# A change to a kernel

A Trainium2 kernel in Tile. Each change is traced through the code before it is run; then its result is given, and at the end why.

## The inputs

From the reference program:

~~~python
kernel_name = 'mk_conv_attn_hybrid_d2_conv_nchw96_e6d9df'
~~~

The reference program's inputs, by name, type and shape:

~~~text
x: float32 [8, 96, 64, 64]
L0_conv_norm_w: float32 [96]
L0_conv_norm_b: float32 [96]
L0_conv_in_proj_w: float32 [384, 96]
L0_conv_in_proj_b: float32 [384]
L0_conv_conv_w: float32 [192, 1, 3, 3]
L0_conv_conv_b: float32 [192]
L0_conv_x_proj_w: float32 [4, 38, 192]
L0_conv_dt_proj_w: float32 [4, 192, 6]
L0_conv_dt_proj_b: float32 [4, 192]
L0_conv_A_log: float32 [4, 192, 16]
L0_conv_Ds: float32 [4, 192]
L0_conv_out_norm_w: float32 [192]
L0_conv_out_norm_b: float32 [192]
L0_conv_out_proj_w: float32 [96, 192]
L0_conv_out_proj_b: float32 [96]
L1_attn_Wqkv: float32 [96, 288]
L1_attn_bqkv: float32 [288]
L1_attn_Wff: float32 [96, 96]
L1_attn_bff: float32 [96]
L1_ffn_W1: float32 [384, 96]
L1_ffn_b1: float32 [384]
L1_ffn_W2: float32 [96, 384]
L1_ffn_b2: float32 [96]
~~~

## The kernel

This version passes the check below.

~~~python
from contextlib import ExitStack
import numpy as np
import concourse.bass as bass
import concourse.tile as tile
from concourse import mybir
from concourse._compat import with_exitstack
from concourse.masks import make_identity
F32 = mybir.dt.float32
F16 = mybir.dt.float16
BF16 = mybir.dt.bfloat16
F8 = mybir.dt.float8e5
AF = mybir.ActivationFunctionType
ALU = mybir.AluOpType
PSUM = bass.MemoryType.PSUM
DRAM = bass.MemoryType.DRAM
DIM = 96
DI = 192
NS = 16
RK = 6
KD = 4
HH = 64
L = HH * HH
F = 512
NCH = L // F
ROWS = F // HH
HID = 384
TC = 128
NT = L // TC
NR = 4
NI = 12
SEG = TC + 1
W6 = 6 * SEG
HQ = TC // 4
LOGEXP = "natural_log_exp_and_others"
@with_exitstack
def vss_attn_ffn(ctx: ExitStack, tc: tile.TileContext, a: dict):
    nc = tc.nc
    x, out = a["x"], a["out"]
    npair = x.shape[0] // 2
    const = ctx.enter_context(tc.tile_pool(name="const", bufs=1))
    dram = ctx.enter_context(tc.tile_pool(name="scratch", bufs=2, space=DRAM))
    def load(name, shape, dtype=F32, part=None):
        t = const.tile(shape, dtype, name=f"c_{name}")
        nc.sync.dma_start(t if part is None else t[part], a[name])
        return t
    nc.scalar.preload_act_table_set(LOGEXP)
    ident = const.tile([128, 128], F32, name="ident")
    make_identity(nc, ident)
    eps5 = const.tile([128, 1], F32, name="eps5")
    nc.vector.memset(eps5, 1e-5)
    gmat = load("gmat", [DIM, DIM])
    c96 = load("c96", [DIM, DIM])
    j96 = load("j96", [DIM, DIM])
    hmask = load("hmask", [DIM, DIM])
    j192 = const.tile([DIM, DIM], F32, name="j192")
    nc.sync.dma_start(j192, a["j192"][0:DIM, 0, 0:DIM])
    c192 = const.tile([DIM, 2, DIM], F32, name="c192")
    nc.sync.dma_start(c192[:, 0], a["c192"][0:DIM, 0, 0:DIM])
    nc.vector.tensor_scalar(c192[:, 1], j192, -1.0, None, ALU.mult)
    nw = load("nw", [DIM, 1])
    nb = load("nb", [DIM, 1])
    winT = load("winT", [DIM, 2 * DI])
    inb = const.tile([128, 2], F32, name="inb")
    nc.sync.dma_start(inb, a["inb"][:, 0])
    convw = load("convw", [128, 2, 9])
    convb = load("convb", [128, 2])
    dtb = load("dtb", [128, KD, 2])
    xw = const.tile([128, KD, 3, 76], F32, name="xw")
    dtw = const.tile([128, KD, 3, 128], F32, name="dtw")
    for k in range(KD):
        nc.sync.dma_start(xw[:, k, :, 0:32], a["xw"][k, :, 0, :, 0:32])
        nc.sync.dma_start(xw[:, k, :, 32:64], a["xw"][k, :, 1, :, 0:32])
        nc.sync.dma_start(xw[:, k, :, 64:76], a["xw"][k, :, 0, :, 32:44])
        nc.sync.dma_start(dtw[64:76, k], a["dtw"][k])
    def cut(name, v, *rest):
        t = const.tile([DIM, 2, *rest], F32, name=f"c_{name}")
        nc.sync.dma_start(t[:, 0], v[0:DIM, 0])
        nc.sync.dma_start(t[0:32, 1], v[DIM:128, 0])
        nc.sync.dma_start(t[32:DIM, 1], v[0:64, 1])
        return t
    ds = cut("ds", a["ds"], KD)
    onw = cut("onw", a["onw"].unsqueeze(2), 1)
    onb = cut("onb", a["onb"].unsqueeze(2), 1)
    woT = cut("woT", a["woT"], DIM)
    inz = cut("inz", a["inb"][:, 1].unsqueeze(2), 1)
    outb = load("outb", [DIM, 1])
    wkv = load("wkv", [DIM + 1, 2 * DIM])
    wqT = load("wqT", [DIM, DIM + 1])
    wff = load("wff", [DIM, DIM])
    bff = load("bff", [DIM + 1, DIM], part=slice(DIM, DIM + 1))
    dsum = const.tile([DIM, 2], F32, name="dsum")
    nc.vector.tensor_reduce(dsum, ds, mybir.AxisListType.X, ALU.add)
    ad = dram.tile([KD, DI, NS], F32, name="ad", bufs=1)
    awd = dram.tile([KD, 128, 16, 128], F32, name="awd", bufs=1)
    with tc.tile_pool(name="aprep", bufs=1) as wp:
        am = wp.tile([128, KD, 2, NS], F32, name="am")
        nc.sync.dma_start(am, a["alog"])
        nc.scalar.activation(am, am, AF.Exp)
        nc.vector.tensor_scalar(am, am, -1.0, None, ALU.mult)
        for k in range(KD):
            nc.sync.dma_start(ad[k, 0:128], am[:, k, 0])
            nc.sync.dma_start(ad[k, 128:DI], am[0:64, k, 1])
        for k in range(KD):
            aw = wp.tile([128, 16, 128], F32, name="awp", bufs=4)
            nc.gpsimd.memset(aw, 0.0)
            for m in range(8):
                for r in range(NR):
                    c0 = 48 * (m % 4) + NI * r
                    t = aw[4 * m + r :: 32, r::4, NS * m : NS * m + NS]
                    v = ad[k, c0 : c0 + NI].rearrange("(q e) n -> q e n", e=3)
                    nc.sync.dma_start(t[:, 0:3], v)
                    nc.sync.dma_start(t[0::2, 3], v[1::2, 0])
            nc.sync.dma_start(awd[k], aw)
    w1q = const.tile([DIM, HID], F8, name="w1q")
    w2q = const.tile([128, 3, DIM], F8, name="w2q")
    b1q = const.tile([128, 3], F32, name="b1q")
    b2q = const.tile([DIM, 1], F32, name="b2q")
    with tc.tile_pool(name="wprep", bufs=1) as wp:
        w1 = wp.tile([DIM, HID], F32, name="w1")
        nc.sync.dma_start(w1, a["w1T"])
        nc.vector.tensor_copy(w1q, w1, saturate=False)
        w2 = wp.tile([128, 3, DIM], F32, name="w2")
        nc.sync.dma_start(w2, a["w2T"])
        nc.vector.tensor_copy(w2q, w2, saturate=False)
        b1 = wp.tile([128, 3], F32, name="b1")
        nc.sync.dma_start(b1, a["b1"])
        b18 = wp.tile([128, 3], F8, name="b18")
        nc.vector.tensor_copy(b18, b1, saturate=False)
        nc.vector.tensor_copy(b1q, b18)
        b2 = wp.tile([DIM, 1], F32, name="b2")
        nc.sync.dma_start(b2, a["b2"])
        b28 = wp.tile([DIM, 1], F8, name="b28")
        nc.vector.tensor_copy(b28, b2, saturate=False)
        nc.vector.tensor_copy(b2q, b28)
    def half(T):
        return 1 if T == 2 else 0
    def front(pair, xi, zs, ybuf):
        with ExitStack() as st:
            p1 = st.enter_context(tc.tile_pool(name="p1", bufs=1))
            tmp = st.enter_context(tc.tile_pool(name="p1t", bufs=2))
            ps = st.enter_context(tc.tile_pool(name="p1ps", bufs=4, space=PSUM))
            diag = p1.tile([128, 2, 9, 128], F32, name="diag")
            for j in range(2):
                for t in range(9):
                    nc.vector.tensor_scalar(
                        diag[:, j, t, :], ident, convw[:, j, t : t + 1], None, ALU.mult
                    )
            pad = [t.rearrange("p (h w) -> p h w", w=HH + 2) for t in ybuf]
            for t in ybuf:
                nc.gpsimd.memset(t, 0.0)
            xts = []
            for b in range(2):
                xt = p1.tile([DIM, L], F32, name="xt", bufs=2)
                xts.append(xt)
                nc.sync.dma_start(xt, x[2 * pair + b])
                bst = tmp.tile([DIM, NCH, 6], F32, name="bst")
                for c in range(NCH):
                    nc.vector.bn_stats(bst[:, c, :], xt[:, bass.ts(c, F)])
                mv = tmp.tile([DIM, 2], F32, name="mv")
                nc.vector.bn_aggr(mv, bst.rearrange("p c s -> p (c s)"))
                gps = ps.tile([128, F], F32, name="gps", tag="ps")
                nc.tensor.matmul(gps[:DIM, 0:1], gmat, mv[:, 0:1], start=True, stop=True)
                gm = tmp.tile([DIM, 1], F32, name="gm")
                nc.vector.tensor_copy(gm, gps[:DIM, 0:1])
                gd = tmp.tile([DIM, 1], F32, name="gd")
                nc.vector.tensor_tensor(gd, mv[:, 0:1], gm, ALU.subtract)
                gv = tmp.tile([DIM, 1], F32, name="gv")
                nc.vector.scalar_tensor_tensor(gv, gd, gd, mv[:, 1:2], ALU.mult, ALU.add)
                vps = ps.tile([128, F], F32, name="vps", tag="ps")
                nc.tensor.matmul(vps[:DIM, 0:1], gmat, gv, start=True, stop=True)
                gr = tmp.tile([DIM, 1], F32, name="gr")
                nc.scalar.activation(gr, vps[:DIM, 0:1], AF.Ln, bias=eps5[:DIM])
                nc.scalar.activation(gr, gr, AF.Exp, scale=-0.5)
                nc.vector.tensor_scalar(xt, xt, gm, gr, ALU.subtract, ALU.mult)
                for c in range(NCH):
                    cs = bass.ts(c, F)
                    cps = ps.tile([128, F], F32, name="cps", tag="ps")
                    nc.tensor.matmul(cps[:DIM], c96, xt[:, cs], start=True, stop=True)
                    sq = tmp.tile([DIM, F], F32, name="sq")
                    nc.scalar.activation(sq, cps[:DIM], AF.Square)
                    vp = ps.tile([128, F], F32, name="vp", tag="ps")
                    nc.tensor.matmul(vp[:DIM], j96, sq, start=True, stop=True)
                    rs = tmp.tile([DIM, F], F32, name="rs")
                    nc.scalar.activation(rs, vp[:DIM], AF.Ln, bias=eps5[:DIM])
                    nc.scalar.activation(rs, rs, AF.Exp, scale=-0.5)
                    nc.vector.tensor_tensor(xt[:, cs], cps[:DIM], rs, ALU.mult)
                    nc.vector.tensor_scalar(xt[:, cs], xt[:, cs], nw, nb, ALU.mult, ALU.add)
            for b in range(2):
                xt = xts[b]
                lo = slice(64 * b, 64 * b + 64)
                for c in range(NCH):
                    cs = bass.ts(c, F)
                    r0 = c * ROWS
                    pm = ps.tile([128, F], F32, name="pm", tag="ps")
                    nc.tensor.matmul(pm, winT[:, 0:128], xt[:, cs], start=True, stop=True)
                    pl = ps.tile([128, F], F32, name="pl", tag="ps")
                    nc.tensor.matmul(pl[lo], winT[:, 128:DI], xt[:, cs], start=True, stop=True)
                    nc.scalar.activation(
                        pad[b][:, r0 + 1 : r0 + 1 + ROWS, 1 : HH + 1],
                        pm.rearrange("p (h w) -> p h w", w=HH),
                        AF.Identity, bias=inb[:, 0:1],
                    )
                    nc.scalar.activation(
                        pad[2][lo, r0 + 1 : r0 + 1 + ROWS, 1 : HH + 1],
                        pl[lo].rearrange("p (h w) -> p h w", w=HH),
                        AF.Identity, bias=inb[lo, 1:2],
                    )
                    zt = tmp.tile([DIM, 2, F], F32, name="zt")
                    for g in range(2):
                        pz = ps.tile([128, F], F32, name="pz", tag="ps")
                        nc.tensor.matmul(
                            pz[:DIM], winT[:, DI + g * DIM : DI + (g + 1) * DIM], xt[:, cs],
                            start=True, stop=True,
                        )
                        nc.scalar.activation(
                            zt[:, g], pz[:DIM], AF.Silu, bias=inz[:, g]
                        )
                    nc.sync.dma_start(zs[b, :, :, cs].rearrange("g p l -> p g l"), zt)
            for T in range(3):
                for c in range(NCH):
                    r0 = c * ROWS
                    pc = ps.tile([128, F], F32, name="pc", tag="ps")
                    for t in range(9):
                        dy, dx = divmod(t, 3)
                        nc.tensor.matmul(
                            pc, diag[:, half(T), t, :],
                            pad[T][:, r0 + dy : r0 + dy + ROWS, dx : dx + HH],
                            start=(t == 0), stop=(t == 8),
                        )
                    nc.scalar.activation(
                        xi[T][:, bass.ts(c, F)], pc, AF.Silu, bias=convb[:, half(T) : half(T) + 1]
                    )
    def spread(dst, T, src):
        if T < 2:
            nc.sync.dma_start(dst(DI * T, 128), src)
        else:
            for b in range(2):
                nc.sync.dma_start(dst(DI * b + 128, 64), src[64 * b : 64 * b + 64])
    def prepare(xi, us, dl, du, bs, cs_):
        with ExitStack() as st:
            tmp = st.enter_context(tc.tile_pool(name="p2", bufs=3))
            ps = st.enter_context(tc.tile_pool(name="p2ps", bufs=3, space=PSUM))
            pd = st.enter_context(tc.tile_pool(name="p2pd", bufs=4, space=PSUM))
            for T in range(3):
                spread(lambda o, n: us[o : o + n], T, xi[T])
            dlv = dl.rearrange("k c s r i t -> k c (s r i) t")
            duv = du.rearrange("k c s r i t -> k c (s r i) t")
            for o in range(2):
                for c in range(NCH):
                    cs = bass.ts(c, F)
                    if o == 0:
                        u = [t[:, cs] for t in xi]
                    else:
                        u = []
                        for T in range(3):
                            ut = tmp.tile([128, F], F32, name=f"u{T}", bufs=2)
                            nc.gpsimd.tensor_copy(
                                ut.rearrange("p (w h) -> p w h", h=HH),
                                xi[T].rearrange("p (h w) -> p w h", w=HH)[:, bass.ts(c, ROWS), :],
                            )
                            u.append(ut)
                    for k in (o, o + 2):
                        pt = ps.tile([128, F], F32, name="pt")
                        for T in range(3):
                            nc.tensor.matmul(
                                pt[:76], xw[:, k, T], u[T], start=(T == 0), stop=(T == 2)
                            )
                        S = tmp.tile([128, F], F32, name="S")
                        nc.scalar.activation(S[:76], pt[:76], AF.Copy)
                        nc.sync.dma_start(bs[k, :, cs], S[0:32])
                        nc.sync.dma_start(cs_[k, :, cs], S[32:64])
                        for T in range(3):
                            pq = pd.tile([128, F], F32, name="pq")
                            nc.tensor.matmul(
                                pq, dtw[64:76, k, T], S[64:76], start=True, stop=True
                            )
                            d = tmp.tile([128, F], F32, name="delta")
                            nc.scalar.activation(
                                d, pq, AF.Softplus, bias=dtb[:, k, half(T) : half(T) + 1]
                            )
                            q = tmp.tile([128, F], F32, name="du")
                            nc.vector.tensor_tensor(q, d, u[T], ALU.mult)
                            j = slice(c * F // TC, (c + 1) * F // TC)
                            for v, t in ((dlv, d), (duv, q)):
                                spread(
                                    lambda o, n: v[k, j, o : o + n].rearrange("j p t -> p j t"),
                                    T, t.rearrange("p (j t) -> p j t", t=TC),
                                )
            nc.scalar.preload_act_table_set(LOGEXP)
    def scan(dl, du, bs, cs_, ys):
        with ExitStack() as st:
            st.enter_context(tc.manual_schedule())
            one = st.enter_context(tc.tile_pool(name="s1", bufs=1))
            wk = st.enter_context(tc.tile_pool(name="s2", bufs=2))
            ring = st.enter_context(tc.tile_pool(name="s4", bufs=4))
            pp = st.enter_context(tc.tile_pool(name="sps", bufs=1, space=PSUM))
            da = [pp.tile([128, 2 * F], F32, name=f"da{i}") for i in range(3)]
            yp = [pp.tile([128, F], F32, name=f"yp{i}") for i in range(2)]
            cw = [one.tile([128, 8, TC], F32, name=f"cw{i}") for i in range(3)]
            for t in da + yp:
                nc.vector.memset(t, 0.0)
            for t in cw:
                nc.vector.memset(t, 0.0)
            steps = []
            for k in range(KD):
                order = range(NT) if k < 2 else range(NT - 1, -1, -1)
                steps += [(k, c, i == 0) for i, c in enumerate(order)]
            N = len(steps)
            aw, dm, bt, dut, dbu, hs, yev = {}, {}, {}, {}, {}, {}, {}
            def load(s):
                if s >= N:
                    return
                k, c, first = steps[s]
                ts = bass.ts(c, TC)
                if first:
                    aw[k] = wk.tile([128, 16, 128], F32, name="aw")
                    nc.sync.dma_start(aw[k], awd[k])
                dm[s] = wk.tile([128, 4, TC], F32, name="dm")
                v = dl[k, c].rearrange("s r (q e) t -> q (s r) e t", q=4)
                nc.sync.dma_start(
                    dm[s][:, 0:3].rearrange("p e t -> p (e t)"),
                    v.rearrange("q p e t -> q p (e t)"),
                )
                for q in (0, 2):
                    nc.sync.dma_start(dm[s][32 * q : 32 * q + 32, 3], v[q + 1, :, 0])
                bt[s] = wk.tile([128, TC], F32, name="bt")
                for b in range(2):
                    nc.sync.dma_start(
                        bt[s][64 * b : 64 * b + 64],
                        bs[k, NS * b : NS * b + NS, ts].unsqueeze(0).to_broadcast([4, NS, TC]),
                    )
                for m in range(8):
                    b = m // 4
                    nc.sync.dma_start(
                        cw[s % 3][NS * m : NS * m + NS, m, :], cs_[k, NS * b : NS * b + NS, ts]
                    )
            def fetch(g):
                if g >= 4 * N:
                    return
                k, c, _ = steps[g // 4]
                dut[g] = ring.tile([128, NI, TC], F32, name="dut")
                nc.sync.dma_start(
                    dut[g],
                    du[k, c, :, g % 4].rearrange("s i t -> s (i t)").unsqueeze(1)
                    .to_broadcast([8, NS, NI * TC]),
                )
            def segs(t, back):
                o = 1 if back else 0
                return t[:, o : o + NI * SEG].rearrange("p (i u) -> p i u", u=SEG)
            def times(t):
                return t[:, 0 : NI * SEG].rearrange("p (i u) -> p i u", u=SEG)[:, :, 1:]
            def drive(g):
                if g >= 4 * N:
                    return
                s, r = divmod(g, 4)
                k, c, first = steps[s]
                back = k >= 2
                t = wk.tile([128, NI * SEG + 1], F32, name="dbu")
                start = segs(t, back)[:, :, TC if back else 0]
                if first:
                    nc.gpsimd.memset(start, 0.0)
                else:
                    nc.gpsimd.tensor_copy(
                        start, times(hs[s - 1][:, :, r])[:, :, 0 if back else TC - 1]
                    )
                nc.gpsimd.tensor_tensor(
                    times(t), dut.pop(g),
                    bt[s].unsqueeze(1).to_broadcast([128, NI, TC]), ALU.mult,
                )
                dbu[g] = t
            def decay(p):
                if p >= 8 * N:
                    return
                s, v = divmod(p, 8)
                r, hf = divmod(v, 2)
                k = steps[s][0]
                t = da[p % 3]
                cut = F - 3 * SEG - 1
                for e, u, x0, x1 in (
                    (0, 0, 0, TC), (4, 1, 0, TC), (1, 0, 0, TC), (5, 1, 0, TC), (2, 0, 0, TC),
                    (3, 1, cut, TC), (3, 0, 0, cut),
                ):
                    q, ii = 2 * hf + u, e - 3 * u
                    lo = e * SEG + 1
                    nc.tensor.matmul(
                        t[:, lo + x0 : lo + x1], aw[k][32 * q : 32 * q + 32, 4 * ii + r, :],
                        dm[s][32 * q : 32 * q + 32, ii, x0:x1], start=True, stop=True,
                    )
                e = t[:, 0:W6].rearrange("p (i u) -> p i u", u=SEG)[:, :, 1:]
                nc.scalar.activation(e, e, AF.Exp)
            def run(p):
                s, v = divmod(p, 8)
                r, hf = divmod(v, 2)
                if v == 0:
                    hs[s] = wk.tile([128, NI * SEG + 1, NR], F32, name="h")
                o = 1 if steps[s][0] >= 2 else 0
                d = slice(None, None, -1) if o else slice(None)
                w = slice(W6 * hf + o, W6 * hf + o + W6)
                nc.vector.tensor_tensor_scan(
                    hs[s][:, w, r][:, d], da[p % 3][:, o : o + W6][:, d],
                    dbu[4 * s + r][:, w][:, d], 0.0, ALU.mult, ALU.add,
                )
            def sums(s, f):
                if f == 0:
                    yev[s] = wk.tile([128, HQ, 48], F32, name="yev")
                h = hs[s][:, 1:, :].rearrange("p (i u) r -> p i u r", u=SEG)
                y = yp[f % 2]
                for j in range(8):
                    for q in range(4):
                        t = HQ * q + 8 * f + j
                        nc.tensor.matmul(
                            y[32 * q : 32 * q + 8, 48 * j : 48 * j + 48]
                            .rearrange("p (r i) -> p i r", r=NR),
                            cw[s % 3][:, :, t], h[:, :, t, :], start=True, stop=True,
                        )
                nc.scalar.activation(
                    yev[s][:, 8 * f : 8 * f + 8, :].rearrange("p j e -> p (j e)"),
                    y[:, 0 : 8 * 48], AF.Copy,
                )
            def store(s):
                k, c, _ = steps[s]
                for q in range(4):
                    t0 = c * TC + q * HQ
                    nc.sync.dma_start(ys[k, :, t0 : t0 + HQ, :], yev[s][32 * q : 32 * q + 8])
            load(0)
            load(1)
            for g in range(3):
                fetch(g)
            drive(0)
            decay(0)
            decay(1)
            for s in range(N + 1):
                for v in range(8):
                    p = 8 * s + v
                    if s < N:
                        if v % 2 == 0:
                            fetch(p // 2 + 3)
                            drive(p // 2 + 1)
                        decay(p + 2)
                        run(p)
                    if s > 0:
                        if v in (1, 2, 4, 5):
                            sums(s - 1, (1, 2, 4, 5).index(v))
                        if v == 6:
                            store(s - 1)
                    if v == 1 and 0 < s < N:
                        load(s + 1)
    def back(pair, ys, us, zs, t1):
        with ExitStack() as st:
            tmp = st.enter_context(tc.tile_pool(name="bk", bufs=2))
            psy = st.enter_context(tc.tile_pool(name="bky", bufs=2, space=PSUM))
            psc = st.enter_context(tc.tile_pool(name="bkc", bufs=2, space=PSUM))
            psv = st.enter_context(tc.tile_pool(name="bkv", bufs=2, space=PSUM))
            pso = st.enter_context(tc.tile_pool(name="bko", bufs=2, space=PSUM))
            for c in range(NCH):
                cs = bass.ts(c, F)
                for b in range(2):
                    zt = tmp.tile([DIM, 2, F], F32, name="z3")
                    nc.sync.dma_start(zt, zs[b, :, :, cs].rearrange("g p l -> p g l"))
                    ut = tmp.tile([DIM, 2, F], F32, name="ut")
                    nc.sync.dma_start(
                        ut,
                        us[DI * b : DI * b + DI, cs].rearrange("(g p) l -> p g l", p=DIM),
                    )
                    xr = tmp.tile([DIM, F], F32, name="xr")
                    nc.sync.dma_start(xr, x[2 * pair + b, :, cs])
                    yk = tmp.tile([128, KD, 4, DI], F32, name="yk")
                    for k in range(KD):
                        for e in range(4):
                            v = ys[k, 4 * b + e]
                            yd = yk[:, k, :, 48 * e : 48 * e + 48]
                            if k % 2 == 0:
                                nc.sync.dma_start(
                                    yd, v[cs].rearrange("(p j) e -> p j e", j=4)
                                )
                            else:
                                v = v.rearrange("(w g j) e -> w g j e", w=HH, j=4)
                                for g in range(2):
                                    nc.sync.dma_start(
                                        yd[64 * g : 64 * g + 64], v[:, 2 * c + g]
                                    )
                    yt = tmp.tile([DIM, 2, F], F32, name="yt")
                    for g in range(2):
                        py = psy.tile([128, F], F32, name="py")
                        for k in range(KD):
                            for j in range(4):
                                if k % 2 == 0:
                                    o = py[:DIM].rearrange("p (n j) -> p n j", j=4)[:, :, j]
                                else:
                                    o = py[:DIM].rearrange("p (g j w) -> p g j w", g=2, j=4)[
                                        :, :, j
                                    ]
                                nc.tensor.matmul(
                                    o, yk[:, k, j, g * DIM : (g + 1) * DIM], ident,
                                    start=(k + j == 0), stop=(k + j == KD + 2),
                                )
                        nc.vector.scalar_tensor_tensor(
                            yt[:, g], ut[:, g], dsum[:, g : g + 1], py[:DIM], ALU.mult, ALU.add
                        )
                    yc = []
                    sq = tmp.tile([DIM, 2, F], F32, name="sq")
                    for g in range(2):
                        p = psc.tile([128, F], F32, name="yc")
                        for i in range(2):
                            nc.tensor.matmul(
                                p[:DIM], c192[:, i ^ g], yt[:, i], start=(i == 0), stop=(i == 1)
                            )
                        nc.scalar.activation(sq[:, g], p[:DIM], AF.Square)
                        yc.append(p)
                    pv = psv.tile([128, F], F32, name="yv")
                    for g in range(2):
                        nc.tensor.matmul(
                            pv[:DIM], j192, sq[:, g], start=(g == 0), stop=(g == 1)
                        )
                    rs = tmp.tile([DIM, F], F32, name="yrs")
                    nc.scalar.activation(rs, pv[:DIM], AF.Ln, bias=eps5[:DIM])
                    nc.scalar.activation(rs, rs, AF.Exp, scale=-0.5)
                    po = pso.tile([128, F], F32, name="po")
                    for g in range(2):
                        gt = tmp.tile([DIM, F], F32, name=f"g{g}")
                        nc.vector.scalar_tensor_tensor(
                            gt, yc[g][:DIM], onw[:, g], rs, ALU.mult, ALU.mult
                        )
                        nc.vector.scalar_tensor_tensor(
                            gt, gt, onb[:, g], zt[:, g], ALU.add, ALU.mult
                        )
                        nc.tensor.matmul(
                            po[:DIM], woT[:, g], gt, start=(g == 0), stop=(g == 1)
                        )
                    nc.vector.scalar_tensor_tensor(
                        t1[b][:, cs], po[:DIM], outb, xr, ALU.add, ALU.add
                    )
    def tail(pair, t1):
        with ExitStack() as st:
            big = st.enter_context(tc.tile_pool(name="tb", bufs=1))
            tmp = st.enter_context(tc.tile_pool(name="tt", bufs=3))
            ps = st.enter_context(tc.tile_pool(name="tps", bufs=6, space=PSUM))
            psm = st.enter_context(tc.tile_pool(name="tpm", bufs=1, space=PSUM))
            def bank(name):
                return ps.tile([128, F], F32, name=name, tag="ps")
            def norm(src, dst, **kw):
                cp = bank("ncp")
                nc.tensor.matmul(cp[:DIM], c96, src, start=True, stop=True)
                sq = tmp.tile([DIM, F], F32, name="nsq")
                nc.scalar.activation(sq, cp[:DIM], AF.Square)
                vp = bank("nvp")
                nc.tensor.matmul(vp[:DIM], j96, sq, start=True, stop=True)
                rs = tmp.tile([DIM, F], F32, name="nrs")
                nc.scalar.activation(rs, vp[:DIM], AF.Ln, bias=eps5[:DIM])
                nc.scalar.activation(rs, rs, AF.Exp, scale=-0.5)
                nc.vector.tensor_tensor(dst, cp[:DIM], rs, ALU.mult, **kw)
            tn = [big.tile([DIM + 1, L], F32, name=f"tn{b}") for b in range(2)]
            for b in range(2):
                nc.gpsimd.memset(tn[b][DIM : DIM + 1], 1.0)
            pm = [psm.tile([128, F], F32, name=f"pm{b}", tag=f"pm{b}") for b in range(2)]
            nblk = L // 128
            for c in range(NCH):
                for b in range(2):
                    norm(t1[b][:, bass.ts(c, F)], tn[b][0:DIM, bass.ts(c, F)])
                for b in range(2):
                    for i in range(2 * c, 2 * c + 2):
                        pk = bank("pk")
                        for j in range(2):
                            nc.tensor.matmul(
                                pk[:, j * 2 * DIM : (j + 1) * 2 * DIM],
                                tn[b][:, bass.ts(2 * i + j, 128)], wkv, start=True, stop=True,
                            )
                        kv = tmp.tile([128, 2, 2, DIM], F32, name="kv")
                        nc.scalar.activation(
                            kv.rearrange("p j s e -> p (j s e)"), pk[:, : 4 * DIM], AF.Copy
                        )
                        for j in range(2):
                            nc.tensor.matmul(
                                pm[b][:DIM, :DIM], kv[:, j, 1], kv[:, j, 0],
                                start=(2 * i + j == 0), stop=(2 * i + j == nblk - 1),
                            )
            hm = []
            for b in range(2):
                mt = tmp.tile([DIM, DIM], F32, name="mt")
                nc.vector.tensor_tensor(mt, pm[b][:DIM, :DIM], hmask, ALU.mult)
                pg = bank("pg")
                nc.tensor.matmul(pg[:DIM, :DIM], mt, wff, start=True, stop=True)
                gs = tmp.tile([DIM, DIM], F32, name="gs")
                nc.vector.tensor_copy(gs, pg[:DIM, :DIM])
                ph = bank("ph")
                nc.tensor.matmul(ph[: DIM + 1, :DIM], wqT, gs, start=True, stop=True)
                hb = tmp.tile([DIM + 1, DIM], F32, name="hm")
                nc.vector.tensor_copy(hb, ph[: DIM + 1, :DIM])
                nc.vector.tensor_tensor(
                    hb[DIM : DIM + 1], hb[DIM : DIM + 1], bff[DIM : DIM + 1], ALU.add
                )
                hm.append(hb)
            def ffn(b, c):
                cs = bass.ts(c, F)
                pa = bank("pa")
                nc.tensor.matmul(pa[:DIM], hm[b], tn[b][:, cs], start=True, stop=True)
                t2 = tmp.tile([DIM, F], F32, name="t2")
                nc.vector.tensor_tensor(t2, t1[b][:, cs], pa[:DIM], ALU.add)
                tq = tmp.tile([DIM, F], F8, name="tq")
                norm(t2, tq, saturate=False)
                yield
                hq = tmp.tile([128, 3, F], F8, name="hq")
                for m in range(3):
                    p1 = bank("pf1")
                    nc.tensor.matmul(p1, w1q[:, bass.ts(m, 128)], tq, start=True, stop=True)
                    h16 = tmp.tile([128, F], F16, name="h16")
                    nc.scalar.activation(h16, p1, AF.Copy)
                    nc.vector.tensor_scalar(h16, h16, b1q[:, m : m + 1], 0.0, ALU.add, ALU.max)
                    nc.vector.tensor_copy(hq[:, m], h16, saturate=False)
                yield
                p2 = bank("pf2")
                for m in range(3):
                    nc.tensor.matmul(
                        p2[:DIM], w2q[:, m], hq[:, m], start=(m == 0), stop=(m == 2)
                    )
                y16 = tmp.tile([DIM, F], F16, name="y16")
                nc.scalar.activation(y16, p2[:DIM], AF.Copy)
                nc.vector.tensor_scalar(y16, y16, b2q, None, ALU.add)
                ot = tmp.tile([DIM, F], F32, name="ot")
                nc.gpsimd.tensor_tensor(ot, t2, y16, ALU.add)
                nc.sync.dma_start(out[2 * pair + b, :, cs], ot)
            going = []
            work = [(b, c) for c in range(NCH) for b in range(2)]
            for i in range(len(work) + 2):
                if i < len(work):
                    going.append(ffn(*work[i]))
                going = [g for g in going if next(g, 0) is None]
    for pair in range(npair):
        zs = dram.tile([2, 2, DIM, L], F32, name="zs")
        us = dram.tile([2 * DI, L], F32, name="us")
        dl = dram.tile([KD, NT, 8, NR, NI, TC], F32, name="dl")
        du = dram.tile([KD, NT, 8, NR, NI, TC], F32, name="du")
        bs = dram.tile([KD, 2 * NS, L], F32, name="bs")
        cs_ = dram.tile([KD, 2 * NS, L], F32, name="cs")
        ys = dram.tile([KD, 8, L, 48], F32, name="ys")
        with tc.tile_pool(name="xip", bufs=1) as xp:
            xi = [xp.tile([128, L], F32, name=f"xi{T}") for T in range(3)]
            with tc.tile_pool(name="yp", bufs=1) as yp:
                ybuf = [yp.tile([128, (HH + 2) ** 2], F32, name=f"y{T}") for T in range(3)]
                front(pair, xi, zs, ybuf)
            prepare(xi, us, dl, du, bs, cs_)
        scan(dl, du, bs, cs_, ys)
        with tc.tile_pool(name="t1p", bufs=1) as tp:
            t1 = [tp.tile([DIM, L], F32, name=f"t1_{b}") for b in range(2)]
            back(pair, ys, us, zs, t1)
            tail(pair, t1)
def _lay_out(i):
    import ml_dtypes
    f = np.float32
    def two(v):
        v = np.asarray(v, f)
        return np.ascontiguousarray(
            np.stack([v[:128], np.concatenate([v[128:], v[128:]])], axis=1)
        )
    d = {}
    x = np.asarray(i["x"], f)
    d["x"] = np.ascontiguousarray(x.reshape(x.shape[0], DIM, L))
    d["nw"] = np.asarray(i["L0_conv_norm_w"], f).reshape(DIM, 1)
    d["nb"] = np.asarray(i["L0_conv_norm_b"], f).reshape(DIM, 1)
    d["winT"] = np.ascontiguousarray(np.asarray(i["L0_conv_in_proj_w"], f).T)
    inb = np.asarray(i["L0_conv_in_proj_b"], f)
    d["inb"] = np.ascontiguousarray(np.stack([two(inb[:DI]), two(inb[DI:])], axis=1))
    d["convw"] = two(np.asarray(i["L0_conv_conv_w"], f).reshape(DI, 9))
    d["convb"] = two(i["L0_conv_conv_b"])
    xp = np.asarray(i["L0_conv_x_proj_w"], f)
    wd = xp[:, :RK].transpose(0, 2, 1)
    wb = xp[:, RK : RK + NS].transpose(0, 2, 1)
    wc = xp[:, RK + NS :].transpose(0, 2, 1)
    xw = np.zeros((KD, 128, 2, 3, 128), f)
    dtw = np.zeros((KD, 12, 3, 128), f)
    dpw = np.asarray(i["L0_conv_dt_proj_w"], f).transpose(0, 2, 1)
    places = [(0, 0, slice(0, 128), slice(0, 128)), (1, 1, slice(0, 128), slice(0, 128)),
              (2, 0, slice(0, 64), slice(128, 192)), (2, 1, slice(64, 128), slice(128, 192))]
    for T, b, rows, ch in places:
        for base in (0, 64, 96):
            o = base + NS * b
            xw[:, rows, 0, T, o : o + NS] = wb[:, ch]
            xw[:, rows, 1, T, o : o + NS] = wc[:, ch]
        o = 32 + RK * b
        xw[:, rows, 0, T, o : o + RK] = wd[:, ch]
        dtw[:, RK * b : RK * (b + 1), T, rows] = dpw[:, :, ch]
    d["xw"], d["dtw"] = xw, dtw
    d["dtb"] = np.ascontiguousarray(
        two(np.asarray(i["L0_conv_dt_proj_b"], f).T).transpose(0, 2, 1)
    )
    d["ds"] = two(np.asarray(i["L0_conv_Ds"], f).T)
    d["alog"] = np.ascontiguousarray(
        two(np.asarray(i["L0_conv_A_log"], f).transpose(1, 0, 2)).transpose(0, 2, 1, 3)
    )
    d["onw"] = two(i["L0_conv_out_norm_w"])
    d["onb"] = two(i["L0_conv_out_norm_b"])
    d["woT"] = two(np.asarray(i["L0_conv_out_proj_w"], f).T)
    d["outb"] = np.asarray(i["L0_conv_out_proj_b"], f).reshape(DIM, 1)
    wqkv = np.asarray(i["L1_attn_Wqkv"], f)
    bqkv = np.asarray(i["L1_attn_bqkv"], f)
    waug = np.concatenate([wqkv, bqkv[None]], axis=0)
    d["wkv"] = np.ascontiguousarray(waug[:, DIM:])
    d["wqT"] = np.ascontiguousarray(waug[:, :DIM].T)
    d["wff"] = np.asarray(i["L1_attn_Wff"], f)
    d["bff"] = np.asarray(i["L1_attn_bff"], f).reshape(1, DIM)
    d["w1T"] = np.ascontiguousarray(np.asarray(i["L1_ffn_W1"], f).T)
    d["b1"] = np.ascontiguousarray(np.asarray(i["L1_ffn_b1"], f).reshape(3, 128).T)
    d["w2T"] = np.ascontiguousarray(
        np.asarray(i["L1_ffn_W2"], f).T.reshape(3, 128, DIM).transpose(1, 0, 2)
    )
    d["b2"] = np.asarray(i["L1_ffn_b2"], f).reshape(DIM, 1)
    e = np.arange(DIM)
    d["gmat"] = ((e[:, None] // 3 == e[None] // 3) / 3.0).astype(f)
    d["j96"] = np.full((DIM, DIM), 1.0 / DIM, f)
    d["c96"] = (np.eye(DIM) - 1.0 / DIM).astype(f)
    d["hmask"] = ((e[:, None] // 16 == e[None] // 16) * 16.0**-0.5).astype(f)
    p = np.arange(128)
    one = np.ones((128, 128))
    h0, h1 = (p < 64) * 1.0, (p >= 64) * 1.0
    j192 = np.stack(
        [one, h0[:, None] * one, h1[:, None] * one, one * h0[None], one * h1[None],
         np.outer(h0, h0) + np.outer(h1, h1)], axis=1) / DI
    eye = np.eye(128)
    same = np.stack([eye, 0 * eye, 0 * eye, 0 * eye, 0 * eye, eye], axis=1)
    d["j192"] = np.ascontiguousarray(j192.astype(f))
    d["c192"] = np.ascontiguousarray((same - j192).astype(f))
    sel = np.zeros((128, 3, NS, 128), f)
    for n in range(NS):
        for base in (0, 64, 96):
            sel[base + n, 0, n, :] = 1.0
            sel[base + NS + n, 1, n, :] = 1.0
            sel[base + n, 2, n, :64] = 1.0
            sel[base + NS + n, 2, n, 64:] = 1.0
    d["sel"] = sel.astype(ml_dtypes.bfloat16)
    return d
def kernel(**inputs):
    import concourse.bacc as _bacc
    import concourse.tile as _tile
    from concourse import mybir as _mybir
    from concourse.bass_utils import run_bass_kernel_spmd as _run
    arrays = {f"in_{n}_dram": v for n, v in _lay_out(inputs).items()}
    shape = tuple(inputs["x"].shape)
    nc = _bacc.Bacc("TRN2", target_bir_lowering=False, num_devices=1)
    aps = {}
    for n, v in arrays.items():
        t = nc.dram_tensor(n, v.shape, _mybir.dt.from_np(v.dtype), kind="ExternalInput")
        aps[n[3:-5]] = t.ap()
    o = nc.dram_tensor("out_0_dram", (shape[0], DIM, L), F32, kind="ExternalOutput")
    aps["out"] = o.ap()
    with _tile.TileContext(nc) as tc:
        vss_attn_ffn(tc, aps)
    r = _run(nc, [arrays], core_ids=[0])
    return r.results[0]["out_0_dram"].reshape(shape)
~~~

## The check

Each version is built for the chip and then run in the instruction-level simulator with its race detector on. The run must end, and the outputs must be finite and agree with the reference within bounds. A version can fail by a data race, a semaphore race, a deadlock, NaN or inf, wrong values, a read of memory that it has not written, or a refusal by the build. The simulator fills memory that was never written with NaN and refuses most reads of bytes that still belong to an earlier tile. Tile gives a tile its slot at its first write; tiles of one tag take their slots in the order in which the code first writes them, while other ready work may be reordered; a deadlock over slots is found when the kernel is built. The race detector takes semaphore waits and drains, with what follows from them, as order. Queue order serves between TensorE's matmuls and transposes, except in the row-tile case below; on another engine it does not order a compute instruction's write after an earlier compute instruction's read, whatever the distance. It also counts as data races, when nothing orders them, two engines on one PSUM bank and 32-partition quadrant, reads included; two matmuls from different row tiles of one tiling mode into one bank and quadrant; and two Pool instructions in which different Q7 cores both read or both write the same 16 partitions, the cores being counted from each operand's start partition. A wait on an engine's compute instruction covers its earlier compute instructions. Most reads of SBUF or PSUM bytes last written under another tensor's name are refused, padding included.

## Change 1, to the kernel above

~~~diff
--- before.py
+++ after.py
@@ -26,6 +26,7 @@
 HID = 384
 TC = 128
 NT = L // TC
+NB = 4
 NR = 4
 NI = 12
 SEG = TC + 1
@@ -243,7 +244,7 @@
             pd = st.enter_context(tc.tile_pool(name="p2pd", bufs=4, space=PSUM))
             for T in range(3):
                 spread(lambda o, n: us[o : o + n], T, xi[T])
-            dlv = dl.rearrange("k c s r i t -> k c (s r i) t")
+            dlv = dl[: KD * NT].rearrange("(k c) s r i t -> k c (s r i) t", k=KD)
             duv = du.rearrange("k c s r i t -> k c (s r i) t")
             for o in range(2):
                 for c in range(NCH):
@@ -296,7 +297,7 @@
             pp = st.enter_context(tc.tile_pool(name="sps", bufs=1, space=PSUM))
             da = [pp.tile([128, 2 * F], F32, name=f"da{i}") for i in range(3)]
             yp = [pp.tile([128, F], F32, name=f"yp{i}") for i in range(2)]
-            cw = [one.tile([128, 8, TC], F32, name=f"cw{i}") for i in range(3)]
+            cw = [one.tile([128, 8, NB * TC], F32, name=f"cw{i}") for i in range(2)]
             for t in da + yp:
                 nc.vector.memset(t, 0.0)
             for t in cw:
@@ -311,28 +312,33 @@
                 if s >= N:
                     return
                 k, c, first = steps[s]
-                ts = bass.ts(c, TC)
                 if first:
                     aw[k] = wk.tile([128, 16, 128], F32, name="aw")
                     nc.sync.dma_start(aw[k], awd[k])
                 dm[s] = wk.tile([128, 4, TC], F32, name="dm")
-                v = dl[k, c].rearrange("s r (q e) t -> q (s r) e t", q=4)
+                v = dl[k * NT + c]
                 nc.sync.dma_start(
-                    dm[s][:, 0:3].rearrange("p e t -> p (e t)"),
-                    v.rearrange("q p e t -> q p (e t)"),
+                    dm[s].rearrange("p e t -> p (e t)"),
+                    bass.AP(v.tensor, v.offset, [[3 * TC, 4], [NI * TC, 32], [1, 4 * TC]]),
                 )
-                for q in (0, 2):
-                    nc.sync.dma_start(dm[s][32 * q : 32 * q + 32, 3], v[q + 1, :, 0])
-                bt[s] = wk.tile([128, TC], F32, name="bt")
+            def load_bc(s):
+                if s >= N:
+                    return
+                k, c, _ = steps[s]
+                c0 = c // NB * NB * TC
+                ts = slice(c0, c0 + NB * TC)
+                i = s // NB
+                bt[i] = wk.tile([128, NB * TC], F32, name="bt")
                 for b in range(2):
                     nc.sync.dma_start(
-                        bt[s][64 * b : 64 * b + 64],
-                        bs[k, NS * b : NS * b + NS, ts].unsqueeze(0).to_broadcast([4, NS, TC]),
+                        bt[i][64 * b : 64 * b + 64],
+                        bs[k, NS * b : NS * b + NS, ts].unsqueeze(0)
+                        .to_broadcast([4, NS, NB * TC]),
                     )
                 for m in range(8):
                     b = m // 4
                     nc.sync.dma_start(
-                        cw[s % 3][NS * m : NS * m + NS, m, :], cs_[k, NS * b : NS * b + NS, ts]
+                        cw[i % 2][NS * m : NS * m + NS, m, :], cs_[k, NS * b : NS * b + NS, ts]
                     )
             def fetch(g):
                 if g >= 4 * N:
@@ -365,7 +371,8 @@
                     )
                 nc.gpsimd.tensor_tensor(
                     times(t), dut.pop(g),
-                    bt[s].unsqueeze(1).to_broadcast([128, NI, TC]), ALU.mult,
+                    bt[s // NB][:, bass.ts(c % NB, TC)].unsqueeze(1)
+                    .to_broadcast([128, NI, TC]), ALU.mult,
                 )
                 dbu[g] = t
             def decay(p):
@@ -402,27 +409,36 @@
                 )
             def sums(s, f):
                 if f == 0:
-                    yev[s] = wk.tile([128, HQ, 48], F32, name="yev")
+                    yev[s] = (
+                        yev.pop(s - 1) if s % 2
+                        else wk.tile([128, 2, HQ, 48], F32, name="yev")
+                    )
                 h = hs[s][:, 1:, :].rearrange("p (i u) r -> p i u r", u=SEG)
                 y = yp[f % 2]
                 for j in range(8):
                     for q in range(4):
                         t = HQ * q + 8 * f + j
+                        tb = steps[s][1] % NB * TC + t
                         nc.tensor.matmul(
                             y[32 * q : 32 * q + 8, 48 * j : 48 * j + 48]
                             .rearrange("p (r i) -> p i r", r=NR),
-                            cw[s % 3][:, :, t], h[:, :, t, :], start=True, stop=True,
+                            cw[s // NB % 2][:, :, tb], h[:, :, t, :], start=True, stop=True,
                         )
                 nc.scalar.activation(
-                    yev[s][:, 8 * f : 8 * f + 8, :].rearrange("p j e -> p (j e)"),
+                    yev[s][:, steps[s][1] % 2, 8 * f : 8 * f + 8, :].rearrange("p j e -> p (j e)"),
                     y[:, 0 : 8 * 48], AF.Copy,
                 )
             def store(s):
                 k, c, _ = steps[s]
+                c = min(c, steps[s - 1][1])
                 for q in range(4):
-                    t0 = c * TC + q * HQ
-                    nc.sync.dma_start(ys[k, :, t0 : t0 + HQ, :], yev[s][32 * q : 32 * q + 8])
+                    nc.sync.dma_start(
+                        ys[k, :, c * TC : (c + 2) * TC, :]
+                        .rearrange("m (c q j) e -> q m c (j e)", c=2, q=4)[q],
+                        yev[s][32 * q : 32 * q + 8].rearrange("p c j e -> p c (j e)"),
+                    )
             load(0)
+            load_bc(0)
             load(1)
             for g in range(3):
                 fetch(g)
@@ -441,10 +457,12 @@
                     if s > 0:
                         if v in (1, 2, 4, 5):
                             sums(s - 1, (1, 2, 4, 5).index(v))
-                        if v == 6:
+                        if v == 6 and s % 2 == 0:
                             store(s - 1)
                     if v == 1 and 0 < s < N:
                         load(s + 1)
+                    if v == 3 and s % NB == 1:
+                        load_bc(s + NB - 1)
     def back(pair, ys, us, zs, t1):
         with ExitStack() as st:
             tmp = st.enter_context(tc.tile_pool(name="bk", bufs=2))
@@ -628,7 +646,7 @@
     for pair in range(npair):
         zs = dram.tile([2, 2, DIM, L], F32, name="zs")
         us = dram.tile([2 * DI, L], F32, name="us")
-        dl = dram.tile([KD, NT, 8, NR, NI, TC], F32, name="dl")
+        dl = dram.tile([KD * NT + 1, 8, NR, NI, TC], F32, name="dl")
         du = dram.tile([KD, NT, 8, NR, NI, TC], F32, name="du")
         bs = dram.tile([KD, 2 * NS, L], F32, name="bs")
         cs_ = dram.tile([KD, 2 * NS, L], F32, name="cs")
~~~

### Trace

1. The hunks, in the diff's order.
- `NB = 4` is added.
- `dlv` is now built from `dl[: KD * NT]`, with k and c split out of the leading dim.
- `cw` goes from three tiles [128, 8, 128] to two tiles [128, 8, 512].
- `load` drops `bt`, `cw` and the extra q loop. One DMA fills all of `dm[s]` through a hand-built `bass.AP` on `dl`.
- `load_bc` is new and fills `bt[i]` [128, 512] and `cw[i % 2]` for four steps.
- `drive` reads a 128-wide slice of `bt[s // NB]`.
- `sums` keeps one `yev` [128, 2, 32, 48] for two steps and indexes `cw` with `tb`.
- `store` writes two chunks in four DMAs.
- The main loop stores on even s only and calls `load_bc(s + NB - 1)` at v == 3, s % 4 == 1.
- `dl` becomes [129, 8, 4, 12, 128] in DRAM.

2. `dlv`: the slice keeps rows 0..127 and "(k c)" with k=4 gives c=32, so [k, j] is row 32k+j, the row `load` takes as `dl[k * NT + c]`. The eight j slices of 4 chunks cover all 32 per k. Rows 0..127 are fully written in (s r i): T=0 writes channels 0..127, T=1 writes 192..319, and T=2 writes 128..191 and 320..383. Row 128 lies outside the slice.

3. Space, per partition, in `scan`. `cw` is 2 x 16384 = 32768, `aw` 16384, `dm` 4096, `bt` 4096, `dbu` about 12416, `h` about 49600, `yev` 24576, `dut` 24576. That totals about 168500. Constants come to roughly 18500 (`dtw` 6144, `xw` 3648, `winT` 1536 and small ones). About 187000 against roughly 208 KiB = 212992 leaves more than 5 KiB, so there is room. PSUM tiles are unchanged.

4. Does `bt` arrive before its reader, and is its slot free? `load_bc(0)` writes i=0 before `drive(0)`. At s=1, v=3, `load_bc(4)` writes i=1; its first reader is `drive(16)`, issued at p=30 (s=3, v=6). At s=5, `load_bc(8)` writes i=2 into the slot of i=0, whose last reader `drive(15)` was issued at p=28. At s=121, `load_bc(124)` writes i=31; at s=125 the argument is 128 and it returns. No slot waits on a later reader, and Tile supplies the waits for tile accesses.

5. `cw`: i=2 overwrites `cw[0]` at s=5, v=3. The last `sums` on group 0 is `sums(3, 3)`, issued at s=4, v=5. At s=5 `sums(4, ...)` reads `cw[4 // 4 % 2]` = `cw[1]`. Only diagonal blocks [16m:16m+16, m, :] are rewritten, so the memset zeros elsewhere persist across all 512 columns. This closes.

6. Indices within a group. Forward s=0..3 has c=0..3, c0=0. Backward s=64..67 has c=31..28, and `c // NB * NB` gives 28 for each. `c % NB` then picks 3,2,1,0, the right window. Middle trip s=37: k=1, c=5, group i=9 covers c=4..7, c%4=1. `tb` for c=31, t=127 is 511, within 512. The `cw` operand is [128, 8] with one free stride of 512 elements in SBUF, a legal free-dim step.

7. `yev`: s=0 makes a tile, s=1 pops it. Halves are picked by c%2, so forward writes 0 then 1, backward writes 1 then 0. At loop s=2, v=6, `store(1)` runs after `sums(1, 3)` at v=5. c=min(1,0)=0; backward, `store(65)` gives min(30,31)=30, even. The last, loop s=128, is `store(127)` with chunks 1 and 0. Pairs never straddle k, as NT is even. The next tile (s=4) reuses the first slot after `store(1)` was issued.

8. `store` shapes: destination "q m c (j e)" at [q] is [8, 2, 1536], source `yev[s][32q:32q+8]` is [8, 2, 1536]. Position c*128+q*32+j matches HQ*q+8f+j. The source partitions come from dim 0 only, as the Trainium skill's SBUF page demands. Every byte of those 8 rows has been written by eight activations.

9. The `dm` DMA. Old source: q step 3*128, (s r) step 12*128, run 3*128. The new one keeps both steps with run 512, so ii=3 is the next channel. For q=0,1,2 it is channel 3(q+1) of the same (s, r), and for q=0,2 that is what the removed loop put there. The destination is the full [128, 512], the same element count as [4, 32, 512].

10. What about q=3? It reads channels 9..12, and channel 12 is the next (s r) row's channel 0. For (s r)=31 that lies in the next chunk. One chunk is 8*4*12*128 = 49152 elements. The end within it is 1152 + 31*1536 + 512 = 49280, 128 elements beyond.

11. For row 31 (k=0, c=31) the extra comes from row 32, written in `prepare` under `dl`. For row 127 (k=3, c=31, first reached at s=96, since k=3 runs backward) it comes from row 128, elements 0..127. The allocation `[KD * NT + 1, ...]` keeps that inside the tensor. Who writes it? `dlv` covers rows 0..127 only, `scan` only reads `dl`, and no memset touches it. Nobody writes it on any pair.

12. Does compute consume it? It lands at `dm[96][127, 3, :]`. `decay` uses ii=3 only for (e=3, u=0), where q=2*hf is 0 or 2: partitions 0..31 and 64..95. The matmul never sees partition 127 at ii=3, so the values and outputs would stay correct. The DMA itself nevertheless reads 512 bytes of DRAM never written. The check counts a read of unwritten memory as a failure, and the removed loop had confined itself to `for q in (0, 2)` on written data.

13. Forecast: group loading, slot turnover, paired stores and space all close. The one fault met is certain on every schedule: the `load(96)` DMA, issued at s=95, reads the unwritten first 128 elements of `dl[128]`. What keeps this short of certainty is that the bytes are never used, so a simulator that lets a DMA copy fill values silently would pass it. By the stated check, a refused read of unwritten memory is expected.

Verdict before the run: it reads memory that it has not written, or goes out of bounds (chance of passing: 38 in 100).

### Result

The version produced NaN or inf.

~~~text
NonfiniteError: dl_457 has 128 nan elements, 0.1953125%
~~~

## Trying a fix

Steps 11 and 13 found it: the 128 NaN elements of `dl_457` are the first 128 of `dl[128]`, 0.1953125% of the 65536 that `load(96)` reads. A writer is needed once per pair, and `prepare`, which fills `dl`, is the place.

~~~diff
--- before.py
+++ after.py
@@ -245,4 +245,5 @@
             for T in range(3):
                 spread(lambda o, n: us[o : o + n], T, xi[T])
+            nc.sync.dma_start(dl[KD * NT, 0, 0, 0:1], ident[0:1])
             dlv = dl[: KD * NT].rearrange("(k c) s r i t -> k c (s r i) t", k=KD)
             duv = du.rearrange("k c s r i t -> k c (s r i) t")
~~~

The added DMA writes exactly 128 finite floats from row 0 of `ident` to the padding, in each pair's own `dl`, and `decay` never uses them. Both sides are [1, 128] F32, and no on-chip space is added. The remaining risk is a fault hidden behind `load(96)`, such as the dependency of the hand-built access pattern or the late paired stores; the trace closes the latter. Chance of passing: 88 in 100.

The patched version passed the check.

The pass confirms that row 128 was the only thing this check objected to. The patch cures the fault: the 128 elements are now written for each pair before `load` can read them. It gives the DMA a defined source and changes no output, as the bytes stay unused. It costs one small DMA per pair and takes back no part of the change. Leaving q=3 out of the fourth column would also have served, with a split DMA. The patched version was not run on a chip.

## Why change 1 failed

The check fills memory that was never written with NaN, and the message shows that a DMA's source is tested whether or not its bytes are used later. Before the change, `for q in (0, 2)` and the three-channel main DMA read only channels that `dlv` had written. By the code, a chip would copy stale bytes from inside the allocation to partition 127 and never use them, so its results would not change.

The trace in hindsight. The forecast had the right cause; the message reports it as NaN found in `dl_457` rather than as a refused read. Steps 10 and 11 decided it, and step 12, which holds, explains why the patch can write any finite value. The result settles the doubt in step 13 whether a DMA copy could carry fill values silently: it could not. The first run had passed the build, so the space of step 3 was already found to suffice. It stopped at its message, so it said nothing of `bt`, `cw`, `yev` and `store` in what came after; the pass of the patched version, which keeps those lines, now bears out the trace on them together, though no run tested one of them alone.

To carry over. When several DMAs are merged into one hand-built access pattern that reads past a row into the next, compute the last element for the last chunk and find who writes it. Padding the allocation keeps the read in bounds but does not write the bytes.
